# Moving the first twelve row-maximum score products of head 1 from the attention phase into the tail of the input-projection phase

A Trainium2 kernel in raw Bass, reviewed for correctness before it was run.

## The reference

~~~python
import numpy as np
import jax
import jax.numpy as jnp
def _softmax(x, axis=-1):
    return jax.nn.softmax(x, axis=axis)
def _gelu(x):
    return jax.nn.gelu(x, approximate=True)
def _silu(x):
    return jax.nn.silu(x)
def _sigmoid(x):
    return jax.nn.sigmoid(x)
def _layernorm(x, axis=-1, eps=1e-05):
    m = jnp.mean(x, axis=axis, keepdims=True)
    v = jnp.var(x, axis=axis, keepdims=True)
    return (x - m) / jnp.sqrt(v + eps)
def _scatter_add(tgt, idx, src, axis=0):
    return tgt.at[idx].add(src)
def _segment_sum(src, seg, n):
    return jax.ops.segment_sum(src, seg, n)
kernel_name = 'mk_prb_d1_jaxref_r4_80b870'
def setup_inputs(seed: int=0):
    np.random.seed(seed)
    _w = jnp.asarray
    def _L0_attn_setup():
        import jax, jax.numpy as jnp
        import numpy as np
        HEADS = 32
        key = jax.random.key(seed)
        ks = jax.random.split(key, 5)
        H = 1024
        B, S = (2, 512)
        w_scale = 1.0 / np.sqrt(H)
        return {'x': jax.random.normal(ks[0], (B, S, H), dtype=jnp.float32), 'attn_qkvw': jax.random.normal(ks[1], (H, 3 * H), dtype=jnp.float32) * w_scale, 'attn_qkvb': jax.random.normal(ks[2], (3 * H,), dtype=jnp.float32) * 0.02, 'attn_ow': jax.random.normal(ks[3], (H, H), dtype=jnp.float32) * w_scale, 'attn_ob': jax.random.normal(ks[4], (H,), dtype=jnp.float32) * 0.02}
    _L0_attn_in = _L0_attn_setup()
    def _L0_ffn_setup():
        import jax, jax.numpy as jnp
        import numpy as np
        IN_F = 1024
        OUT_F = 1024
        RANK = 8
        NUM_EXPERTS = 64
        TOP_K = 16
        ROUTER_DIM = 16
        ALPHA = 32
        SCALING = ALPHA / TOP_K
        BOTTLENECK = NUM_EXPERTS * RANK
        key = jax.random.key(seed)
        ks = jax.random.split(key, 5)
        x = jax.random.normal(ks[0], (4, 1024, IN_F), dtype=jnp.float32)
        bound_a = float(np.sqrt(6.0 / IN_F))
        A_w = jax.random.uniform(ks[1], (BOTTLENECK, IN_F), jnp.float32, -bound_a, bound_a)
        B_w = jax.random.normal(ks[2], (OUT_F, BOTTLENECK), dtype=jnp.float32) * 0.02
        Wq_w = jax.random.normal(ks[3], (ROUTER_DIM, IN_F), dtype=jnp.float32) * 0.02
        keys = jax.random.normal(ks[4], (NUM_EXPERTS, ROUTER_DIM), dtype=jnp.float32) * 0.01
        return {'x': x, 'A_w': A_w, 'B_w': B_w, 'Wq_w': Wq_w, 'keys': keys}
    _L0_ffn_in = _L0_ffn_setup()
    _d = {'L0_attn_x': _L0_attn_in['x'], 'L0_attn_attn_qkvw': _L0_attn_in['attn_qkvw'], 'L0_attn_attn_qkvb': _L0_attn_in['attn_qkvb'], 'L0_attn_attn_ow': _L0_attn_in['attn_ow'], 'L0_attn_attn_ob': _L0_attn_in['attn_ob'], 'L0_ffn_A_w': _L0_ffn_in['A_w'], 'L0_ffn_B_w': _L0_ffn_in['B_w'], 'L0_ffn_Wq_w': _L0_ffn_in['Wq_w'], 'L0_ffn_keys': _L0_ffn_in['keys']}
    _x0 = _d['L0_attn_x']
    _d['L0_attn_x'] = jax.random.normal(jax.random.fold_in(jax.random.key(seed), 1), (1, 2048, 1024), dtype=_x0.dtype)
    del _x0
    return _d
def reference(L0_attn_x, L0_attn_attn_qkvw, L0_attn_attn_qkvb, L0_attn_attn_ow, L0_attn_attn_ob, L0_ffn_A_w, L0_ffn_B_w, L0_ffn_Wq_w, L0_ffn_keys):
    def _L0_attn_ref(x, attn_qkvw, attn_qkvb, attn_ow, attn_ob):
        import jax, jax.numpy as jnp
        import numpy as np
        HEADS = 32
        B, S, H = x.shape
        hd = H // HEADS
        scale = 1.0 / np.sqrt(hd)
        qkv = x @ attn_qkvw + attn_qkvb
        qkv = qkv.reshape(B, S, 3, HEADS, hd)
        q = jnp.transpose(qkv[:, :, 0], (0, 2, 1, 3))
        k = jnp.transpose(qkv[:, :, 1], (0, 2, 1, 3))
        v = jnp.transpose(qkv[:, :, 2], (0, 2, 1, 3))
        scores = jnp.einsum('bhqd,bhkd->bhqk', q, k) * scale
        probs = jax.nn.softmax(scores, axis=-1)
        ctx = jnp.einsum('bhqk,bhkd->bhqd', probs, v)
        ctx = jnp.transpose(ctx, (0, 2, 1, 3)).reshape(B, S, H)
        return ctx @ attn_ow + attn_ob
    def _L0_ffn_ref(x, A_w, B_w, Wq_w, keys):
        import jax, jax.numpy as jnp
        import numpy as np
        IN_F = 1024
        OUT_F = 1024
        RANK = 8
        NUM_EXPERTS = 64
        TOP_K = 16
        ROUTER_DIM = 16
        ALPHA = 32
        SCALING = ALPHA / TOP_K
        BOTTLENECK = NUM_EXPERTS * RANK
        q = jnp.einsum('bsd,rd->bsr', x, Wq_w)
        scores = jnp.einsum('bsr,er->bse', q, keys)
        top_vals, top_idx = jax.lax.top_k(scores, TOP_K)
        top_w = jax.nn.softmax(top_vals, axis=-1)
        gate = jnp.sum(jax.nn.one_hot(top_idx, NUM_EXPERTS, dtype=top_w.dtype) * top_w[..., None], axis=-2)
        z = jnp.einsum('bsd,nd->bsn', x, A_w)
        z = z.reshape(*z.shape[:-1], NUM_EXPERTS, RANK)
        z_gated = (z * gate[..., None]).reshape(*z.shape[:-2], BOTTLENECK)
        out = jnp.einsum('bsn,on->bso', z_gated, B_w) * SCALING
        return out
    x = L0_attn_x
    xn = _layernorm(x, axis=-1)
    x = x + _L0_attn_ref(xn, L0_attn_attn_qkvw, L0_attn_attn_qkvb, L0_attn_attn_ow, L0_attn_attn_ob) + _L0_ffn_ref(xn, L0_ffn_A_w, L0_ffn_B_w, L0_ffn_Wq_w, L0_ffn_keys)
    return x
_drawn_inputs = setup_inputs
def setup_inputs(seed=0):
    import zlib
    import numpy as np
    out = dict(_drawn_inputs(seed))
    spreads = {}
    factors = {'L0_attn_attn_qkvb': 2.833, 'L0_attn_attn_ob': 2.885}
    for name, (base, spread) in spreads.items():
        noise = np.random.default_rng([zlib.crc32(name.encode()), seed]).standard_normal(out[name].shape)
        drawn = base * np.exp(spread * noise) if base else spread * noise
        out[name] = jnp.asarray(drawn.astype(out[name].dtype))
    for name, factor in factors.items():
        out[name] = (out[name] * factor).astype(out[name].dtype)
    return out
~~~

## The kernel before

This version passed the check below.

Parts that the change does not touch are left out, as marked.

~~~python
from contextlib import ExitStack
import concourse.bass as bass
from concourse import mybir
F32 = mybir.dt.float32
F32R = mybir.dt.float32r
ALU = mybir.AluOpType
ACT = mybir.ActivationFunctionType
AX_X = mybir.AxisListType.X
P = 128
T = 2048
D = 1024
HEADS = 32
HD = D // HEADS
SCALE = HD ** -0.5
EPS = 1e-5
KT = D // P
TT = T // P
NQ = 512
QB = T // NQ
CHUNK = NQ // P
EXPERTS = 64
RANK = 8
BOTTLENECK = EXPERTS * RANK
ROUTER = 16
SCALING = 2.0
LOWEST = -3.0e38
ROUTER_BLOCK = 0
QK_BLOCKS = 2 * D // P
Z_BLOCKS = BOTTLENECK // P
Z0 = 1 + QK_BLOCKS
BLOCKS = Z0 + Z_BLOCKS
WROW = KT * P + 1
WSLOT = (KT * P // HD + 1) * HD
V_TILES = 8
V_GROUPS = (D // NQ) * (TT // V_TILES)
V_STEPS = V_GROUPS * KT
V_SLOTS = 4
PACK = 3 * HD
BASE_TILE = 0
CHAIN_TILES = [3, 6, 9, 12, 14]
POOL_TILES = [1, 2, 4, 5, 7, 8, 10, 11, 13, 15]
POOL_ORDER = [2, 3, 4, 5, 6, 7, 8, 9, 10, 11, 12, 13, 15, 14]
LAST_CHAIN_TILES = [3, 6, 9]
LAST_POOL_TILES = [1, 2, 4, 5, 7, 8, 10]
LAST_POOL_ORDER = [2, 3, 4, 5, 6, 7, 8, 9, 10]
LAST_ONES_TILES = [11, 12, 13, 14, 15]
LAST = HEADS - 1
SLOTS = 3
RING = 8
LEAD = 4
TRANSPOSED_AT = TT - LEAD + 1
WIDE_FROM = (HEADS - 2, TT - LEAD)
SUMS_AT, RECIPROCAL_AT = 6, 9
OUT_KT = KT + Z_BLOCKS
READY_KT = OUT_KT - 1
FIRST_KT = 4
FLIP0_AT = (Z_BLOCKS - 1, 1)
EARLY = 6
def wait(eng, sem, value):
    if isinstance(value, int) and value <= 0:
        return
    eng.wait_ge(sem, value)
def project_inputs(nc, x, wcat, wv, vb, keys_t, qk_scr, v_scr, gate_scr, cz_scr, ehi, elo, stage, qk0, q12, k12, v01,
                   part_max0, z3_stored):
    with ExitStack() as ctx:
        def sb(name, shape, dt=F32):
            return ctx.enter_context(nc.sbuf_tensor(name, shape, dt))
        def sem(name):
            return ctx.enter_context(nc.semaphore(name))
        xhi = sb("xhi", [P, KT, T], F32R)
        xlo = sb("xlo", [P, KT, T], F32R)
        wraw = sb("wraw", [P, 2, WSLOT])
        whi = sb("whi", [P, 2, KT * P], F32R)
        wlo = sb("wlo", [P, 2, KT * P], F32R)
        ident = sb("ident", [P, P])
        keys = sb("keys", [2 * ROUTER, EXPERTS])
        vbias = v01[:, :, :, :].rearrange("p u t c -> p (u t c)")
        stats = sb("stats", [P, CHUNK, 2, 6])
        mv = sb("mv", [P, CHUNK, 2])
# ... lines 80 to 84 left out
        ps = ctx.enter_context(nc.psum_tensor("ps_a", [P, 8, NQ], F32))
# ... lines 86 to 133 left out
        rows1_done = sem("rows1_done")
        max0_ready = sem("max0_ready")
        max0_free = sem("max0_free")
        rowmax0_ready = sem("rowmax0_ready")
        flip0_ready = sem("flip0_ready")
        neg0_ready = sem("neg0_ready")
        negmax0_loaded = sem("negmax0_loaded")
        kq1_loaded = sem("kq1_loaded")
        v01_loaded = sem("v01_loaded")
        def quarter(blk, nb):
            return 4 * blk + nb + 1
        def product(blk, nb):
            return 2 * nb + blk + 1 if isinstance(blk, int) and blk < 2 else quarter(blk, nb)
        def hi_count(blk, nb):
            return 4 * blk + nb - 3
# ... lines 149 to 151 left out
        def v_step(n):
            return (KT - 1 + V_TILES) * (n // KT) + (n % KT + 1 if n % KT < KT - 1 else KT - 1 + V_TILES)
        def v_tile(g, j):
            return (KT - 1 + V_TILES) * g + KT + j
        def v_place(g):
            return divmod(g, TT // V_TILES)
        QK_STORED = 32 * QK_BLOCKS // 2
        V_STORED = 16 * V_GROUPS
        v_out = elo[:, :, :].rearrange("p u (v d) -> p (u v) d", v=CHUNK)
        w_router = whi[:, 0, 0:2 * KT * ROUTER].rearrange("p (k m) -> p k m", k=KT)
        raw_router = wraw[:, 0, 0:KT * P].rearrange("p (k m) -> p k m", m=P)
        def router_bank(c):
            return c + 1 if c < QB - 1 else 4
        def transposed(t):
            u = t % 2
            return ps[:, 4 + 2 * u:6 + 2 * u, :].rearrange("p b (k n) -> p (b k) n", n=P)
        def pair(i):
            return [(u, 2 * i + u + 1) for u in range(2)]
        qp0, kp0 = (qk0[:, u, :] for u in range(2))
        def maxima0(q):
            return [divmod(n, QB) for n in range(6 * (q - 2), min(6 * (q - 1), QB * TT))] if q >= 2 else []
        def bank0(t, b):
            return 4 + (QB * t + b) % 4
        block = ctx.enter_context(nc.Block())
        @block.sync
        def _(sp):
            def load_w(blk, slot):
                sp.dma_start(wraw[:, slot, 0:WROW], wcat[bass.ds(blk, 1), :, :].rearrange("a p n -> (a p) n")) \
                    .then_inc(w_loaded[slot], 16)
            def load_gates(b, u):
                for r in range(RANK):
                    sp.dma_start(gates[r::RANK, u, :], gate_scr[16 * b:16 * b + 16, :]) \
                        .then_inc(gates_loaded[u], 16)
            def store_qk(blk, u):
                row = (blk - 1) * P
                for part, ev in ((0, ehi), (1, elo)):
                    sp.dma_start(qk_scr[part, bass.ds(row, P), :], ev[:, u, :]).then_inc(stored[u], 16)
            for t in range(CHUNK):
                sp.dma_start(x_in[:, t, :], x[t * P:(t + 1) * P, :]).then_inc(x_loaded[t], 16)
# ... lines 191 to 252 left out
            for b in range(Z_BLOCKS - 1):
                blk, u = Z0 + b, b % 2
                sp.wait_ge(lo_done, quarter(blk, 3))
                for half in range(2):
                    c = slice(half * T // 2, (half + 1) * T // 2)
                    sp.dma_start(cz_scr[b * P:(b + 1) * P, c], elo[:, u, c]).then_inc(stored[u], 16)
                if blk + 2 < BLOCKS:
                    load_w(blk + 2, (u + 1) % 2)
                    load_gates(b + 2, u)
            def load_head_1(dst, row, parts):
                for r, hl in enumerate(parts):
                    sp.dma_start(dst[r * HD:(r + 1) * HD, 0, :].bitcast(F32), qk_scr[hl, row:row + HD, :]) \
                        .then_inc(kq1_loaded, 16)
            load_head_1(k12, D + HD, (0, 1, 0))
            sp.wait_ge(stored[0], QK_STORED + V_STORED + 32 * 2)
            load_head_1(q12, HD, (0, 0, 1))
            sp.wait_ge(neg0_ready, 1)
            sp.dma_start(qp0[PACK:PACK + 1, :].bitcast(F32), neg_max0[:, :]).then_inc(negmax0_loaded, 16)
            b, u = Z_BLOCKS - 1, (Z_BLOCKS - 1) % 2
            for nb in range(QB):
                c = slice(nb * NQ, (nb + 1) * NQ)
                sp.wait_ge(lo_done, quarter(Z0 + b, nb))
                sp.dma_start(cz_scr[b * P:(b + 1) * P, c], elo[:, u, c]).then_inc(z3_stored, 16)
            sp.wait_ge(v01_loaded, 16 * 2)
            sp.wait_ge(kq1_loaded, 16 * 6)
            sp.wait_ge(negmax0_loaded, 16)
            sp.wait_ge(stored[1], QK_STORED + V_STORED + 32)
        @block.gpsimd
        def _(pool):
# ... lines 282 to 297 left out
            for n in range(V_STEPS):
# ... lines 299 to 301 left out
                if n == KT:
                    for u in range(2):
                        pool.wait_ge(stored[u], QK_STORED)
                    pool.wait_ge(vlo_done, n + 1)
                    pool.memset(qk0[PACK:P, :, :].bitcast(F32), 0.0).then_inc(ones0_done, 1)
                    pool.wait_ge(ones0_done, 1)
                    pool.memset(kp0[PACK:PACK + 1, :].bitcast(F32), 1.0).then_inc(ones0_done, 1)
# ... lines 309 to 311 left out
            pool.wait_ge(wlo_done, BLOCKS)
            pool.wait_ge(lo_done, quarter(Z0 + Z_BLOCKS - 2, 3))
            pool.memset(k12[PACK:P, 0, :].bitcast(F32), 0.0).then_inc(rows1_done, 1)
            pool.wait_ge(rows1_done, 1)
            pool.memset(k12[PACK:PACK + 1, 0, :].bitcast(F32), 1.0).then_inc(rows1_done, 1)
            pool.wait_ge(rows1_done, 2)
            pool.wait_ge(stored[0], QK_STORED + V_STORED + 32 * 2)
            pool.memset(q12[PACK:P, 0, :].bitcast(F32), 0.0).then_inc(rows1_done, 1)
            pool.wait_ge(rows1_done, 3)
        @block.tensor
        def _(pe):
# ... lines 323 to 379 left out
            for t in range(TT):
                last = pe.matmul(ps[:, 6 + t // 8, (t % 8) * EXPERTS:(t % 8 + 1) * EXPERTS],
                                 qr_t[:, t * P:(t + 1) * P], keys[:, :], start=True, stop=True)
            last.then_inc(score_ready, 1)
            qk_block(1, 2)
# ... lines 385 to 392 left out
            for n in range(V_STEPS):
                g, k = divmod(n, KT)
                pe.wait_ge(vlo_done, n + 1)
                for j in range(V_TILES):
                    if k == 0 and g >= 1:
                        pe.wait_ge(v_taken, V_TILES * (g - 1) + j + 1)
                    elif k == 0 and j < QB:
                        pe.wait_ge(lo_done, quarter(Z0 - 1, j))
                    t = V_TILES * v_place(g)[1] + j
                    for i, (xx, w) in enumerate(((xhi, whi), (xlo, whi), (xhi, wlo))):
                        last = pe.matmul(ps[:, j, :], xx[:, k, t * P:(t + 1) * P], v_slot(w, n),
                                         start=(k == 0 and i == 0), stop=(k == KT - 1 and i == 2))
                    if k == KT - 1:
                        last.then_inc(v_ready, 1)
                if k < KT - 1:
                    last.then_inc(v_ready, 1)
            def maximum0(t, b):
                n = QB * t + b
                if n == 0:
                    pe.wait_ge(kq0_loaded, 16 * 6)
                    pe.wait_ge(ones0_done, 2)
                    pe.wait_ge(v_taken, V_TILES * V_GROUPS)
                wait(pe, max0_free, n - 3)
                pe.matmul(ps[:, bank0(t, b), :], qp0[:, t * P:(t + 1) * P], kp0[:, b * NQ:(b + 1) * NQ],
                          start=True, stop=True).then_inc(max0_ready, 1)
            for z in range(Z_BLOCKS):
                blk = Z0 + z
                pe.wait_ge(wlo_done, blk + 1)
                for nb in range(QB):
                    if z == 0:
                        pe.wait_ge(v_taken, V_TILES * (V_GROUPS - 1) + nb + 1)
                    else:
                        pe.wait_ge(lo_done, quarter(blk - 1, nb))
                    left0 = maxima0(QB * z + nb)
                    n = 0
                    for k in range(KT):
                        wk, tk = slice(k * P, (k + 1) * P), slice(nb * NQ, (nb + 1) * NQ)
                        for w, xx in ((whi, xhi), (whi, xlo), (wlo, xhi)):
                            last = pe.matmul(ps[:, nb, :], w[:, (z + 1) % 2, wk], xx[:, k, tk],
                                             start=(n == 0), stop=(n == 3 * KT - 1))
                            n += 1
                        if left0 and k in (0, 1, 3, 4, 5, 6):
                            maximum0(*left0.pop(0))
                        if (z, nb, k) == (*FLIP0_AT, KT // 2):
                            pe.wait_ge(rowmax0_ready, 1)
                            pe.wait_ge(max0_free, QB * TT)
                            pe.transpose(ps[0:TT, 4, 0:P], row_max0[:, :], ident[:, :]).then_inc(flip0_ready, 1)
                    last.then_inc(mm_ready, 1)
        @block.scalar
        def _(act):
            def round_w(blk, slot, loads):
                act.wait_ge(w_loaded[slot], 16 * loads)
                wait(act, mm_ready, product(blk - 2, 3) if not isinstance(blk, int) or blk >= 2 else 0)
                act.activation(whi[:, slot, :], wraw[:, slot, 0:KT * P], ACT.Copy).then_inc(whi_done, 1)
            def deviation(n):
                t = n % CHUNK
                act.wait_ge(var_ready, n + 1)
                act.activation(std[:, t, 0:1], mv[:, t, 1:2], ACT.Sqrt).then_inc(std_ready, 1)
            def normalise(n):
# ... lines 452 to 516 left out
        def _(dve):
# ... lines 518 to 591 left out
            before()
            done(dve.tensor_reduce(gsum[:, :, 0:1], sc, AX_X, ALU.add))
            before()
            done(dve.reciprocal(gsum[:, :, 1:2], gsum[:, :, 0:1]))
# ... lines 596 to 608 left out
            for n in range(V_GROUPS * V_TILES):
                g, j = divmod(n, V_TILES)
                half = v_place(g)[0]
                dve.wait_ge(v_ready, v_tile(g, j))
                dve.wait_ge(stored[j // CHUNK], QK_STORED + 16 * g)
                dve.tensor_tensor(v_out[:, j, :], ps[:, j, :], vbias[:, half * NQ:(half + 1) * NQ], ALU.add) \
                    .then_inc(v_taken, 1)
            for b in range(Z_BLOCKS):
                blk, u = Z0 + b, b % 2
                dve.wait_ge(stored[u], QK_STORED + V_STORED + 32 * (b // 2))
                dve.wait_ge(gates_loaded[u], 16 * RANK * (b // 2 + 1))
                for nb in range(QB):
                    for t, n in maxima0(QB * b + nb):
                        dve.wait_ge(max0_ready, QB * t + n + 1)
                        dve.tensor_reduce(part_max0[:, t, n:n + 1], ps[:, bank0(t, n), :], AX_X, ALU.max) \
                            .then_inc(max0_free, 1)
                    if (QB * TT - 1) in (QB * t + n for t, n in maxima0(QB * b + nb)):
                        dve.wait_ge(max0_free, QB * TT)
                        dve.tensor_reduce(row_max0[:, :], part_max0[:, :, :], AX_X, ALU.max).then_inc(rowmax0_ready, 1)
                    if (b, nb) == FLIP0_AT:
                        dve.wait_ge(flip0_ready, 1)
                        dve.tensor_scalar(neg_max0[:, :].bitcast(F32R), ps[0:TT, 4, 0:P], -1.0, None, ALU.mult) \
                            .then_inc(neg0_ready, 1)
                    c = slice(nb * NQ, (nb + 1) * NQ)
                    dve.wait_ge(mm_ready, quarter(blk, nb))
                    dve.tensor_tensor(elo[:, u, c], ps[:, nb, :], gates[:, u, c], ALU.mult).then_inc(lo_done, 1)
def attend(nc, qk_scr, v_scr, recip_scr, cz_scr, w2, w_early, early_loaded, qk0, q12, k12, v01, part_max0,
           z3_stored, craw, ready_loaded, tail):
    with ExitStack() as ctx:
        def sb(name, shape, dt=F32):
            return ctx.enter_context(nc.sbuf_tensor(name, shape, dt))
        def sem(name):
            return ctx.enter_context(nc.semaphore(name))
        kp = [qk0[:, 1, :], k12[:, 0, :], k12[:, 1, :]]
        qp = [qk0[:, 0, :], q12[:, 0, :], q12[:, 1, :]]
        vh = [v01[:, 0, :, :], v01[:, 1, :, :], sb("vh2", [P, TT, HD])]
        probs = [sb(f"probs{s}", [P, T]) for s in range(RING)]
        psum_p = [sb(f"psum_p{s}", [P, T]) for s in range(2)]
        psum_q = [sb(f"psum_q{s}", [P, T]) for s in range(2)]
        raw_last, sums_b, recip_b, sums_q, recip_q, last_spread = tail
        raw_ctx = [raw_last if s == LAST % 3 else sb(f"raw_ctx{s}", [P, NQ]) for s in range(3)]
        out_ctx = [sb(f"out_ctx{s}", [P, NQ]) for s in range(2)]
        ones = sb("ones", [P, HD])
        part_max = [part_max0, sb("part_max1", [P, TT, QB])]
        row_max = [sb(f"row_max{s}", [P, TT]) for s in range(2)]
        neg_max = [sb(f"neg_max{s}", [TT, P]) for s in range(2)]
        ident = sb("ident_b", [P, P])
        ps = ctx.enter_context(nc.psum_tensor("ps_b", [P, 8, NQ], F32))
        ST_BANKS, RING_BANKS = 3, 4
        RING_BANK, PV_BANK = 3, 7
        ident_done = sem("b_ident_done")
        ones_done = sem("ones_done")
        kq_loaded = [sem(f"kq_loaded{s}") for s in range(SLOTS)]
        v_loaded = [sem(f"v_loaded{s}") for s in range(SLOTS)]
        negmax_loaded = [sem(f"negmax_loaded{s}") for s in range(SLOTS)]
        st_ready = sem("st_ready")
        exp_done = sem("exp_done")
        pv_done = sem("pv_done")
        pool_done = sem("pool_done")
        cleared = sem("cleared")
        chained = [sem("chained0"), sem("chained1")]
        mx_ready = sem("mx_ready")
        mx_free = sem("mx_free")
        rowmax_ready = sem("rowmax_ready")
        neg_ready = sem("neg_ready")
        raw_done = sem("raw_done")
        sum_ready = sem("sum_ready")
        sums_taken = sem("sums_taken")
        sums_spread = sem("sums_spread")
        recip_done = sem("recip_done")
        recip_stored = sem("recip_stored")
        recip_loaded = sem("recip_loaded")
        ctx_ready = sem("ctx_ready")
        ctx_stored = [sem("ctx_stored0"), sem("ctx_stored1")]
        def loads(h):
            return h // SLOTS + (1 if h % SLOTS else 0)
        def kq_count(h):
            return 16 * (7 * (h // SLOTS) + (6 if h % SLOTS == 2 else 0))
        def v_count(h):
            return 16 * (h // SLOTS + (1 if h % SLOTS == 2 else 0))
        def maxima_at(h, t):
            if h == 0:
                first, count = (6 * (t - 1), 6) if t < 6 else (30 + 5 * (t - 6), 5)
                return [(1 + n // 64, n // QB % TT, n % QB) for n in range(first, first + count)] if t else []
            hn, tn = (h + 1, t + LEAD) if t + LEAD < TT else (h + 2, t + LEAD - TT)
            return [(hn, tn, b) for b in range(QB)] if hn < HEADS else []
        ring_order = []
        for h in range(HEADS):
            for t in range(TT):
                ring_order += [("max", *u) for u in maxima_at(h, t)]
                if t == SUMS_AT and h >= 1:
                    ring_order.append(("sum", h - 1, 0, 0))
                if t == TRANSPOSED_AT and h < LAST:
                    ring_order.append(("flip", h + 1, 0, 0))
        ring_order.append(("sum", LAST, 0, 0))
        ring_place = {u: n for n, u in enumerate(ring_order)}
        maxima_until, ready_until = [0], [0]
        for u in ring_order:
            maxima_until.append(maxima_until[-1] + (u[0] == "max"))
            ready_until.append(ready_until[-1] + (u[0] != "sum"))
        def ring_bank(u):
            if u == ("sum", LAST, 0, 0):
                u = ("sum", LAST - 1, 0, 0)
            return RING_BANK + ring_place[u] % RING_BANKS
        all_maxima = maxima_until[-1]
        unused = [RING_BANK + (ring_place["sum", LAST - 1, 0, 0] + i) % RING_BANKS for i in (1, 2)]
        first_wide = 4 * TT * WIDE_FROM[0] + 4 * WIDE_FROM[1]
        wide = [(first_wide + i) % ST_BANKS for i in range(ST_BANKS)] + unused
        def st_bank(n):
            if n < first_wide:
                return n % ST_BANKS
            return wide[(n - first_wide) % len(wide)]
        before_in_bank, last_in_bank = [], {}
        for n in range(4 * TT * HEADS):
            before_in_bank.append(last_in_bank.get(st_bank(n)))
            last_in_bank[st_bank(n)] = n
        def ready_count(u):
            return ready_until[ring_place[u] + 1]
        def wait_ring(eng, u):
            if u == ("sum", LAST, 0, 0):
                eng.wait_ge(sums_taken, LAST)
                return
# ... lines 731 to 734 left out
            if kind == "max":
                eng.wait_ge(mx_free, maxima_until[n + 1])
            elif kind == "sum":
                eng.wait_ge(sums_taken, h + 1)
# ... lines 739 to 765 left out
        def _(sp):
# ... lines 767 to 788 left out
            def invert_sums(h):
# ... lines 790 to 793 left out
                sp.wait_ge(recip_done, h + 1)
                sp.dma_start(recip_scr.rearrange("(p c) -> p c", p=P), recip_q[:, :]).then_inc(recip_stored, 16)
                sp.wait_ge(recip_stored, 16 * (h + 1))
                for b in range(QB):
                    sp.dma_start(recip_b[b * HD:(b + 1) * HD, :],
                                 recip_scr[b * NQ:(b + 1) * NQ].partition_broadcast(HD)).then_inc(recip_loaded, 16)
            def store_ctx(h):
                for b in range(QB):
# ... lines 802 to 804 left out
            def load_ready_rows():
                for s in range(2):
                    sp.wait_ge(ctx_stored[s], 16 * QB * (4 * (READY_KT - Z_BLOCKS) // 2))
                for u in range(2):
                    sp.dma_start(craw[:, u, 0:READY_KT, :],
                                 cz_scr[0:READY_KT * P, u * P:(u + 1) * P].rearrange("(k p) t -> p k t", p=P)) \
                        .then_inc(ready_loaded[u], 16)
            load_keys(2)
            sp.wait_ge(z3_stored, 16 * QB)
            load_queries(2)
            load_values(2)
            sp.dma_start(w_early[:, :, :], w2[0:EARLY * P, :].rearrange("(k p) n -> p k n", p=P)) \
                .then_inc(early_loaded, 16)
            for h in range(HEADS):
                if h >= 1:
# ... lines 820 to 842 left out
        def _(pool):
# ... lines 844 to 852 left out
            pool.wait_ge(ones_done, 3)
            pool.wait_ge(z3_stored, 16 * QB)
            pool.memset(qp[2][PACK:P, :].bitcast(F32), 0.0).then_inc(ones_done, 1)
            pool.wait_ge(ones_done, 4)
            def add(h, t):
# ... lines 858 to 864 left out
                first = acc if n > 1 else tile(h, pool_tiles(h)[0])
                pool.tensor_tensor(acc[:, :], first[:, :], tile(h, t)[:, :], ALU.add).then_inc(pool_done, 1)
            def normalise(h):
                pool.wait_ge(raw_done, h + 1)
# ... lines 869 to 891 left out
        def _(pe):
            def scores_t(h, t, b):
# ... lines 894 to 897 left out
                elif n >= ST_BANKS:
                    pe.wait_ge(mx_free, all_maxima)
                pe.matmul(ps[:, st_bank(n), :], kp[s][:, t * P:(t + 1) * P],
                          qp[s][:, b * NQ:(b + 1) * NQ], start=True, stop=True).then_inc(st_ready, 1)
            def scores(hn, tn, b):
                s = hn % SLOTS
# ... lines 904 to 909 left out
                pe.matmul(ps[:, ring_bank(u), :], qp[s][:, tn * P:(tn + 1) * P],
                          kp[s][:, b * NQ:(b + 1) * NQ], start=True, stop=True).then_inc(mx_ready, 1)
            def transpose_max(h):
                u = ("flip", h, 0, 0)
# ... lines 914 to 917 left out
                pe.transpose(ps[0:TT, ring_bank(u), 0:P], row_max[h % 2][:, :], ident[:, :]).then_inc(mx_ready, 1)
            def values(h, t):
                pe.wait_ge(exp_done, 64 * h + 4 * t + 4)
                if t == 0:
# ... lines 922 to 932 left out
            def sums(h):
# ... lines 934 to 937 left out
                pe.wait_ge(pool_done, pool_count(h, POOL_TILES[-1]))
                sum_of(ring_bank(u), psum_p[h % 2], False, True).then_inc(sum_ready, 1)
            def last_sums(t):
                u = ("sum", LAST, 0, 0)
# ... lines 942 to 979 left out
            pe.wait_ge(pool_done, pool_count(LAST, LAST_POOL_TILES[-1]))
            sum_of(bank, psum_p[LAST % 2], False, True).then_inc(sum_ready, 1)
        @block.scalar
        def _(act):
# ... lines 984 to 987 left out
            def take_sums(h):
                act.wait_ge(sum_ready, h + 1)
                wait(act, sums_spread, 16 * QB * h)
                act.activation(sums_b[:, :], ps[:, ring_bank(("sum", h, 0, 0)), :], ACT.Copy).then_inc(sums_taken, 1)
            def wait_tile(h, t):
                if based(h, t):
# ... lines 994 to 1003 left out
            for h in range(HEADS):
                for t in range(TT):
                    wait_tile(h, t)
                    for b in range(QB):
                        n = 64 * h + 4 * t + b
                        act.wait_ge(st_ready, n + 1)
                        act.activation(tile(h, t)[:, b * NQ:(b + 1) * NQ], ps[:, st_bank(n), :],
                                       ACT.Exp, scale=SCALE).then_inc(exp_done, 1)
                    if t == 0 and h >= 1:
                        take_raw(h - 1)
                    if t == SUMS_AT and h >= 1:
                        take_sums(h - 1)
            take_raw(LAST)
            take_sums(LAST)
        @block.vector
        def _(dve):
            def take_max(hn, tn, b):
                u = ("max", hn, tn, b)
                dve.wait_ge(mx_ready, ready_count(u))
                dve.tensor_reduce(part_max[hn % 2][:, tn, b:b + 1], ps[:, ring_bank(u), :], AX_X, ALU.max) \
                    .then_inc(mx_free, 1)
            def take_transposed(h):
                u = ("flip", h, 0, 0)
                if h >= 3:
                    dve.wait_ge(negmax_loaded[(h - 2) % SLOTS], 16 * loads(h - 2))
                dve.wait_ge(mx_ready, ready_count(u))
                dve.tensor_scalar(neg_max[h % 2][:, :].bitcast(F32R), ps[0:TT, ring_bank(u), 0:P], -1.0, None,
                                  ALU.mult).then_inc(neg_ready, 1)
            def reciprocal(h):
                dve.wait_ge(sums_spread, 16 * QB * (h + 1))
                wait(dve, recip_stored, 16 * h)
                dve.reciprocal(recip_q[:, :], sums_q[:, :]).then_inc(recip_done, 1)
            def row_maxima(h):
                dve.wait_ge(mx_free, 64 * h)
                dve.tensor_reduce(row_max[h % 2][:, :], part_max[h % 2][:, :, :], AX_X, ALU.max) \
                    .then_inc(rowmax_ready, 1)
            for h in range(HEADS):
                for t in range(TT):
                    for u in maxima_at(h, t):
                        take_max(*u)
                    if t == RECIPROCAL_AT and h >= 1:
                        reciprocal(h - 1)
                    if (h + 1, TT - 1, QB - 1) in maxima_at(h, t):
                        row_maxima(h + 1)
                    if t == TRANSPOSED_AT and h < LAST:
                        take_transposed(h + 1)
def project_output(nc, x, w2, bias, cz_scr, w_early, early_loaded, ehi, chi, clo, ob, w_last, v01, recip_scr, craw,
                   ready_loaded, tail, out):
    with ExitStack() as ctx:
        def sb(name, shape, dt=F32):
            return ctx.enter_context(nc.sbuf_tensor(name, shape, dt))
        def sem(name):
            return ctx.enter_context(nc.semaphore(name))
        whi = sb("w2hi", [P, OUT_KT, D], F32R)
        wlo = sb("w2lo", [P, OUT_KT, D], F32R)
        w_late = sb("w2_late", [P, OUT_KT - EARLY - 2, D])
        raw_last, sums_b, recip_b, sums_q, recip_q, last_spread = tail
        xt, res = (ehi[:, i, :].rearrange("p (u d) -> p u d", u=2) for i in range(2))
        ps = ctx.enter_context(nc.psum_tensor("ps_c", [P, 8, NQ], F32))
# ... lines 1063 to 1079 left out
        PIECES = {0: [(0, FIRST_KT), (FIRST_KT, READY_KT), (READY_KT, OUT_KT)], 1: [(0, READY_KT), (READY_KT, OUT_KT)]}
# ... lines 1081 to 1094 left out
        def _(sp):
# ... lines 1096 to 1100 left out
            def load_w(k):
                sp.dma_start(raw_w(k), w2[k * P:(k + 1) * P, :]).then_inc(w_loaded[k - EARLY], 16)
            for k in range(EARLY, EARLY + 3):
                load_w(k)
            sp.wait_ge(last_recip, 1)
            sp.dma_start(recip_scr.rearrange("(p c) -> p c", p=P), recip_q[:, :]).then_inc(last_recip_stored, 16)
            load_w(EARLY + 3)
            sp.wait_ge(last_recip_stored, 16)
            for b in range(QB):
                sp.dma_start(recip_b[b * HD:(b + 1) * HD, :],
                             recip_scr[b * NQ:(b + 1) * NQ].partition_broadcast(HD)).then_inc(last_recip_loaded, 16)
            for k in range(EARLY + 4, OUT_KT):
                load_w(k)
# ... lines 1114 to 1148 left out
        def _(pe):
            def tile(i, u, first=False):
                if not first:
                    pe.wait_ge(chi_done, 2 * i + u + 1)
# ... lines 1153 to 1176 left out
        def _(act):
            def split(i, u):
                act.wait_ge(c_loaded[u], 16 * (i + 1))
                wait(act, mm_ready, 2 * i + u - 1)
                act.activation(chi[:, u, :, :], craw[:, u, :, :], ACT.Copy).then_inc(chi_done, 1)
            def split_piece(u, piece):
                k0, k1 = PIECES[u][piece]
                act.wait_ge(ready_loaded[u] if k1 <= READY_KT else c_loaded[u], 16)
                act.activation(chi[:, u, k0:k1, :], craw[:, u, k0:k1, :], ACT.Copy) \
                    .then_inc(piece_done(u, piece, chi_part, chi_done)[0], 1)
            def split_w(k):
                act.wait_ge(early_loaded if k < EARLY else w_loaded[k - EARLY], 16)
                act.activation(whi[:, k, :], raw_w(k), ACT.Copy).then_inc(whi_done, 1)
            split_piece(0, 0)
# ... lines 1191 to 1242 left out
def build(nc, x, wcat, wv, vb, keys_t, w2, bias, out):
    qk_scr = nc.dram_tensor("qk_scr", [2, 2 * D, T], F32, kind="Internal").ap()
    v_scr = nc.dram_tensor("v_scr", [T, D], F32, kind="Internal").ap()
    gate_scr = nc.dram_tensor("gate_scr", [EXPERTS, T], F32, kind="Internal").ap()
    recip_scr = nc.dram_tensor("recip_scr", [T], F32, kind="Internal").ap()
    cz_scr = nc.dram_tensor("cz_scr", [D + BOTTLENECK, T], F32, kind="Internal").ap()
    with ExitStack() as ctx:
        ctx.enter_context(nc.sbuf_tensor("lead_in", [P, HD], F32))
        with nc.sbuf_tensor("ehi", [P, 2, T], F32) as ehi:
            pass
        qk0 = ctx.enter_context(nc.sbuf_tensor("qk0", [P, 2, T], F32R))
        with nc.sbuf_tensor("elo", [P, 2, T], F32) as elo:
            pass
        with ExitStack() as reuse:
            chi = reuse.enter_context(nc.sbuf_tensor("chi", [P, 2, OUT_KT, P], F32R))
            ob = reuse.enter_context(nc.sbuf_tensor("ob", [P, D], F32))
        q12 = ctx.enter_context(nc.sbuf_tensor("q12", [P, 2, T], F32R))
        with nc.sbuf_tensor("stage", [P, 2 * T], F32) as stage:
            pass
        with ExitStack() as reuse:
            clo = reuse.enter_context(nc.sbuf_tensor("clo", [P, 2, OUT_KT, P], F32R))
            w_last = reuse.enter_context(nc.sbuf_tensor("w2_last", [P, D], F32))
        k12 = ctx.enter_context(nc.sbuf_tensor("k12", [P, 2, T], F32R))
        v01 = ctx.enter_context(nc.sbuf_tensor("v01", [P, 2, TT, HD], F32))
        z3_stored = ctx.enter_context(nc.semaphore("z3_stored"))
        part_max0 = ctx.enter_context(nc.sbuf_tensor("part_max0", [P, TT, QB], F32))
        project_inputs(nc, x, wcat, wv, vb, keys_t, qk_scr, v_scr, gate_scr, cz_scr, ehi, elo, stage, qk0, q12, k12, v01,
                       part_max0, z3_stored)
        w_early = ctx.enter_context(nc.sbuf_tensor("w2_early", [P, EARLY, D], F32))
        early_loaded = ctx.enter_context(nc.semaphore("early_loaded"))
        craw = ctx.enter_context(nc.sbuf_tensor("craw", [P, 2, OUT_KT, P], F32))
        ready_loaded = [ctx.enter_context(nc.semaphore(f"ready_loaded{u}")) for u in range(2)]
        tail = [ctx.enter_context(nc.sbuf_tensor(n, [P, w], F32))
                for n, w in (("raw_last", NQ), ("sums_b", NQ), ("recip_b", NQ), ("sums_q", HD), ("recip_q", HD))]
        tail[-2:] = [q[:, 0:T // P] for q in tail[-2:]]
        tail.append(ctx.enter_context(nc.semaphore("last_spread")))
        attend(nc, qk_scr, v_scr, recip_scr, cz_scr, w2, w_early, early_loaded, qk0, q12, k12, v01, part_max0,
               z3_stored, craw, ready_loaded, tail)
        project_output(nc, x, w2, bias, cz_scr, w_early, early_loaded, ehi, chi, clo, ob, w_last, v01, recip_scr, craw,
                       ready_loaded, tail, out)
def kernel(**inputs):
    import numpy as np
    import concourse.bacc as bacc
    from concourse.bass_utils import run_bass_kernel_spmd
    x = np.ascontiguousarray(inputs["L0_attn_x"]).reshape(T, D)
    qkvw = np.asarray(inputs["L0_attn_attn_qkvw"])
    qkvb = np.asarray(inputs["L0_attn_attn_qkvb"])
    router = np.zeros((D, P), np.float32)
    router[:, :ROUTER] = np.asarray(inputs["L0_ffn_Wq_w"]).T
    cols = np.concatenate([router, qkvw[:, :2 * D], np.asarray(inputs["L0_ffn_A_w"]).T], axis=1)
    wcat = np.zeros((BLOCKS, P, WROW), np.float32)
    wcat[:, :, :KT * P] = cols.reshape(KT, P, BLOCKS, P).transpose(2, 1, 0, 3).reshape(BLOCKS, P, KT * P)
    wcat[1:Z0, :, KT * P] = qkvb[:2 * D].reshape(Z0 - 1, P)
    arrays = {
# ... lines 1297 to 1300 left out
        "keys_t": np.tile(np.asarray(inputs["L0_ffn_keys"]).T, (2, 1)),
        "w2": np.concatenate([np.asarray(inputs["L0_ffn_B_w"]).T, np.asarray(inputs["L0_attn_attn_ow"])], axis=0),
        "bias": np.ascontiguousarray(inputs["L0_attn_attn_ob"]),
    }
    nc = bacc.Bacc("TRN2", target_bir_lowering=False, num_devices=1)
    aps = [nc.dram_tensor(n, a.shape, F32, kind="ExternalInput").ap() for n, a in arrays.items()]
    out = nc.dram_tensor("out", [T, D], F32, kind="ExternalOutput").ap()
# ... lines 1308 to 1311 left out
~~~

## The change

The row maxima of head 1 were all computed during head 0 of `attend`, on top of that head's own work. This version issues the first `NEXT` = 12 of those products in the last two quarters of the Z projection, using PSUM banks 4 to 7, which head 0's maxima have finished with. The partial maxima go into `part_max1`, which is now allocated outside both phases. `maxima_at` and `row_maxima` are adjusted so that `attend` continues at the thirteenth unit with a lighter, more even schedule.

~~~diff
--- before.py
+++ after.py
@@ -54,15 +54,17 @@
 OUT_KT = KT + Z_BLOCKS
 READY_KT = OUT_KT - 1
 FIRST_KT = 4
 FLIP0_AT = (Z_BLOCKS - 1, 1)
+NEXT_AT = {QB * Z_BLOCKS - 2: (3, 4, 5, 6), QB * Z_BLOCKS - 1: tuple(range(KT))}
+NEXT = sum(len(v) for v in NEXT_AT.values())
 EARLY = 6
 def wait(eng, sem, value):
     if isinstance(value, int) and value <= 0:
         return
     eng.wait_ge(sem, value)
 def project_inputs(nc, x, wcat, wv, vb, keys_t, qk_scr, v_scr, gate_scr, cz_scr, ehi, elo, stage, qk0, q12, k12, v01,
-                   part_max0, z3_stored):
+                   part_max0, part_max1, z3_stored):
     with ExitStack() as ctx:
         def sb(name, shape, dt=F32):
             return ctx.enter_context(nc.sbuf_tensor(name, shape, dt))
         def sem(name):
@@ -169,8 +171,11 @@
             return [(u, 2 * i + u + 1) for u in range(2)]
         qp0, kp0 = (qk0[:, u, :] for u in range(2))
         def maxima0(q):
             return [divmod(n, QB) for n in range(6 * (q - 2), min(6 * (q - 1), QB * TT))] if q >= 2 else []
+        def next_maxima(q):
+            first = sum(len(v) for p, v in NEXT_AT.items() if p < q)
+            return [divmod(n, QB) for n in range(first, first + len(NEXT_AT.get(q, ())))]
         def bank0(t, b):
             return 4 + (QB * t + b) % 4
         block = ctx.enter_context(nc.Block())
         @block.sync
@@ -414,8 +419,17 @@
                     pe.wait_ge(v_taken, V_TILES * V_GROUPS)
                 wait(pe, max0_free, n - 3)
                 pe.matmul(ps[:, bank0(t, b), :], qp0[:, t * P:(t + 1) * P], kp0[:, b * NQ:(b + 1) * NQ],
                           start=True, stop=True).then_inc(max0_ready, 1)
+            def maximum1(t, b):
+                n = QB * t + b
+                if n == 0:
+                    pe.wait_ge(neg0_ready, 1)
+                    pe.wait_ge(kq1_loaded, 16 * 6)
+                    pe.wait_ge(rows1_done, 3)
+                pe.wait_ge(max0_free, QB * TT + n - 3)
+                pe.matmul(ps[:, bank0(t, b), :], q12[:, 0, t * P:(t + 1) * P], k12[:, 0, b * NQ:(b + 1) * NQ],
+                          start=True, stop=True).then_inc(max0_ready, 1)
             for z in range(Z_BLOCKS):
                 blk = Z0 + z
                 pe.wait_ge(wlo_done, blk + 1)
                 for nb in range(QB):
@@ -423,8 +437,9 @@
                         pe.wait_ge(v_taken, V_TILES * (V_GROUPS - 1) + nb + 1)
                     else:
                         pe.wait_ge(lo_done, quarter(blk - 1, nb))
                     left0 = maxima0(QB * z + nb)
+                    left1 = next_maxima(QB * z + nb)
                     n = 0
                     for k in range(KT):
                         wk, tk = slice(k * P, (k + 1) * P), slice(nb * NQ, (nb + 1) * NQ)
                         for w, xx in ((whi, xhi), (whi, xlo), (wlo, xhi)):
@@ -432,8 +447,10 @@
                                              start=(n == 0), stop=(n == 3 * KT - 1))
                             n += 1
                         if left0 and k in (0, 1, 3, 4, 5, 6):
                             maximum0(*left0.pop(0))
+                        if left1 and k in NEXT_AT[QB * z + nb]:
+                            maximum1(*left1.pop(0))
                         if (z, nb, k) == (*FLIP0_AT, KT // 2):
                             pe.wait_ge(rowmax0_ready, 1)
                             pe.wait_ge(max0_free, QB * TT)
                             pe.transpose(ps[0:TT, 4, 0:P], row_max0[:, :], ident[:, :]).then_inc(flip0_ready, 1)
@@ -621,8 +638,12 @@
                     for t, n in maxima0(QB * b + nb):
                         dve.wait_ge(max0_ready, QB * t + n + 1)
                         dve.tensor_reduce(part_max0[:, t, n:n + 1], ps[:, bank0(t, n), :], AX_X, ALU.max) \
                             .then_inc(max0_free, 1)
+                    for t, n in next_maxima(QB * b + nb):
+                        dve.wait_ge(max0_ready, QB * TT + QB * t + n + 1)
+                        dve.tensor_reduce(part_max1[:, t, n:n + 1], ps[:, bank0(t, n), :], AX_X, ALU.max) \
+                            .then_inc(max0_free, 1)
                     if (QB * TT - 1) in (QB * t + n for t, n in maxima0(QB * b + nb)):
                         dve.wait_ge(max0_free, QB * TT)
                         dve.tensor_reduce(row_max0[:, :], part_max0[:, :, :], AX_X, ALU.max).then_inc(rowmax0_ready, 1)
                     if (b, nb) == FLIP0_AT:
@@ -632,9 +653,9 @@
                     c = slice(nb * NQ, (nb + 1) * NQ)
                     dve.wait_ge(mm_ready, quarter(blk, nb))
                     dve.tensor_tensor(elo[:, u, c], ps[:, nb, :], gates[:, u, c], ALU.mult).then_inc(lo_done, 1)
 def attend(nc, qk_scr, v_scr, recip_scr, cz_scr, w2, w_early, early_loaded, qk0, q12, k12, v01, part_max0,
-           z3_stored, craw, ready_loaded, tail):
+           part_max1, z3_stored, craw, ready_loaded, tail):
     with ExitStack() as ctx:
         def sb(name, shape, dt=F32):
             return ctx.enter_context(nc.sbuf_tensor(name, shape, dt))
         def sem(name):
@@ -648,9 +669,9 @@
         raw_last, sums_b, recip_b, sums_q, recip_q, last_spread = tail
         raw_ctx = [raw_last if s == LAST % 3 else sb(f"raw_ctx{s}", [P, NQ]) for s in range(3)]
         out_ctx = [sb(f"out_ctx{s}", [P, NQ]) for s in range(2)]
         ones = sb("ones", [P, HD])
-        part_max = [part_max0, sb("part_max1", [P, TT, QB])]
+        part_max = [part_max0, part_max1]
         row_max = [sb(f"row_max{s}", [P, TT]) for s in range(2)]
         neg_max = [sb(f"neg_max{s}", [TT, P]) for s in range(2)]
         ident = sb("ident_b", [P, P])
         ps = ctx.enter_context(nc.psum_tensor("ps_b", [P, 8, NQ], F32))
@@ -687,10 +708,11 @@
         def v_count(h):
             return 16 * (h // SLOTS + (1 if h % SLOTS == 2 else 0))
         def maxima_at(h, t):
             if h == 0:
-                first, count = (6 * (t - 1), 6) if t < 6 else (30 + 5 * (t - 6), 5)
-                return [(1 + n // 64, n // QB % TT, n % QB) for n in range(first, first + count)] if t else []
+                more = QB * LEAD - NEXT
+                first = NEXT + QB * t + min(max(t - 1, 0), more)
+                return [(1 + n // 64, n // QB % TT, n % QB) for n in range(first, first + QB + (1 <= t <= more))]
             hn, tn = (h + 1, t + LEAD) if t + LEAD < TT else (h + 2, t + LEAD - TT)
             return [(hn, tn, b) for b in range(QB)] if hn < HEADS else []
         ring_order = []
         for h in range(HEADS):
@@ -1033,9 +1055,9 @@
                 dve.wait_ge(sums_spread, 16 * QB * (h + 1))
                 wait(dve, recip_stored, 16 * h)
                 dve.reciprocal(recip_q[:, :], sums_q[:, :]).then_inc(recip_done, 1)
             def row_maxima(h):
-                dve.wait_ge(mx_free, 64 * h)
+                dve.wait_ge(mx_free, QB * TT * h - NEXT)
                 dve.tensor_reduce(row_max[h % 2][:, :], part_max[h % 2][:, :, :], AX_X, ALU.max) \
                     .then_inc(rowmax_ready, 1)
             for h in range(HEADS):
                 for t in range(TT):
@@ -1265,19 +1287,20 @@
         k12 = ctx.enter_context(nc.sbuf_tensor("k12", [P, 2, T], F32R))
         v01 = ctx.enter_context(nc.sbuf_tensor("v01", [P, 2, TT, HD], F32))
         z3_stored = ctx.enter_context(nc.semaphore("z3_stored"))
         part_max0 = ctx.enter_context(nc.sbuf_tensor("part_max0", [P, TT, QB], F32))
+        part_max1 = ctx.enter_context(nc.sbuf_tensor("part_max1", [P, TT, QB], F32))
         project_inputs(nc, x, wcat, wv, vb, keys_t, qk_scr, v_scr, gate_scr, cz_scr, ehi, elo, stage, qk0, q12, k12, v01,
-                       part_max0, z3_stored)
+                       part_max0, part_max1, z3_stored)
         w_early = ctx.enter_context(nc.sbuf_tensor("w2_early", [P, EARLY, D], F32))
         early_loaded = ctx.enter_context(nc.semaphore("early_loaded"))
         craw = ctx.enter_context(nc.sbuf_tensor("craw", [P, 2, OUT_KT, P], F32))
         ready_loaded = [ctx.enter_context(nc.semaphore(f"ready_loaded{u}")) for u in range(2)]
         tail = [ctx.enter_context(nc.sbuf_tensor(n, [P, w], F32))
                 for n, w in (("raw_last", NQ), ("sums_b", NQ), ("recip_b", NQ), ("sums_q", HD), ("recip_q", HD))]
         tail[-2:] = [q[:, 0:T // P] for q in tail[-2:]]
         tail.append(ctx.enter_context(nc.semaphore("last_spread")))
-        attend(nc, qk_scr, v_scr, recip_scr, cz_scr, w2, w_early, early_loaded, qk0, q12, k12, v01, part_max0,
+        attend(nc, qk_scr, v_scr, recip_scr, cz_scr, w2, w_early, early_loaded, qk0, q12, k12, v01, part_max0, part_max1,
                z3_stored, craw, ready_loaded, tail)
         project_output(nc, x, w2, bias, cz_scr, w_early, early_loaded, ehi, chi, clo, ob, w_last, v01, recip_scr, craw,
                        ready_loaded, tail, out)
 def kernel(**inputs):
~~~

## The check

The check is the build for the chip, then a run in the instruction-level simulator with its race detector on. The run must end, and the outputs must be finite and agree with the reference within bounds. The ways it can end:

A. it passes
B. a data race: two accesses to the same memory (SBUF, PSUM or DRAM) that nothing orders, a PSUM bank conflict among them
C. a semaphore race: a wait that different increments can meet, or an increment or clear that is not ordered with a wait and can change what the wait sees
D. deadlock or hang: instructions wait on each other for ever, whether the build finds the cycle, the simulator stops, or the run times out
E. NaN or inf turns up in an output or on the way
F. wrong values: finite, but they differ from the reference by more than the check allows
G. a read of memory that was never written or still holds another tile's data, or an access out of bounds
H. the build refuses the kernel: no space, an operand or instruction that the hardware rules do not allow, or a check of the builder such as low-precision accumulation
I. the chip stops the program with an error

## The review, before the run

**Operands of `maximum1`.** `q12[:, 0, :]` lies over `elo[:, 0, :]`, and `k12[:, 0, :]` lies over the first half of `stage`. The quarters concerned are q=14 and q=15, both z=3, where DVE uses `u = 1`. The head-1 loads and memsets of half 0 already happened here, after block 2's `lo_done` and `stored[0]`. PE waits `kq1_loaded, 16 * 6` (all six DMAs) and `rows1_done, 3` (all three memsets). Rows 0–95 and 96–127 are therefore written. Row `PACK` of q is still zero, so these are unshifted scores, as in `scores`.

**PSUM banks.** `maxima0` ends at q=12 with n=63. The transpose at q=13 writes bank 4, and `neg0_ready` says DVE has read it. Unit 0 takes bank 4 after that wait. PE had already waited `max0_free, QB * TT` before the transpose, so banks 5 to 7 are free. From unit 4 on, `QB * TT + n - 3` means that the reduce of unit n−4 is done: unit 4 needs 65, unit 11 needs 72. The Z groups stay in banks 2 and 3, so nothing shares a bank with an open accumulation group.

**Counts.** `next_maxima(14)` is 0..3 and `next_maxima(15)` is 4..11, matching the 4 and 8 values of k. `max0_ready` reaches 76 and DVE's last wait is 64+11+1 = 76. At k=7 the increment of `mm_ready` is still attached to `last`, the Z matmul.

**Deadlock.** PE at q=14 waits for `neg0_ready`, produced by DVE in q=13 before that quarter's `mm_ready` wait. The loads and memsets need only block 2 to be complete. In q=15, units 8 to 11 need reduces 4 to 7, which DVE runs before waiting for `quarter(blk, 3)`. There is no cycle.

**Schedule in `attend`.** `more` = 4.
- t=0 gives 12..15.
- t=1..4 give five each, 16..35.
- t=5..15 give four each, 36..79.

The sequence has no gap or repeat. Unit 63 falls at t=11, before the flip at t=13. Head 2's units 64..79 fall at t=12..15. `row_maxima(1)` waits 52 = 64−12 and `row_maxima(2)` waits 116 = 52+64. `ring_place`, `ready_until` and `all_maxima` are derived from the same list. Dropping twelve units leaves later ring positions unchanged modulo 4, so `unused` and `wide` keep their banks. The PE loop that consumes `maxima_at` is not shown, but t=0 now looks like the four-unit steps of later heads.

**`part_max1`.** The projection writes t=0..2 and `attend` writes t=3..15, so the full reduce reads no unwritten column.

**Space.** The tensor costs 256 bytes more per partition in the first and last phases; `attend` is unchanged. `project_output` goes from about 211,584 to 211,840 bytes by the visible allocations. `project_inputs` lands near 212,500, allowing for the likely hidden small ones. The Trainium skill's SBUF page gives about 208 KiB usable. It fits, with little room.

**Least trusted place.** The last four reduces raise `max0_free` to 73..76 and nobody waits for those values. They read banks 4 to 7 and write `part_max1[:, 2, :]`. In `attend`, PE writes ring banks 3 to 6 at t=0 with no ring wait, and `row_maxima(1)` waits only on `mx_free`. The Trainium skill's VectorE page warns that a same-engine read-after-write needs a semaphore. The reduces precede the final `tensor_tensor(elo...)` in DVE's queue, and SP waits for that one's `lo_done` before leaving the block. The end of the block is also an all-engine barrier that drains each engine. The same boundary already protects the reuse of `ps_a` as `ps_b` and of `xhi` as later buffers. This closes the suspicion.

**Numerics.** These are the same products and the same maxima.

Chances: A 81%, B 6%, C 2%, D 4%, E 1%, F 1%, G 1%, H 4%, I 0%.

Forecast: A

## The result

The version passed the check. It also gave the right result on a Trainium2 chip.

## An earlier try

An earlier version of this change deadlocked:

~~~text
DeadlockException: Deadlock detected!
simulate(): machine quiescent with 35 timeline(s) still parked — deadlock:
  core 0 I-17592: parked on SemWait { wait: SyncWait { sync_type: semaphore, id: 172, ant_name: Some("st_ready"), wait_mode: sem_ge_imm, wait_value: Some(54), wait_reg: None }, receive_overhead_ns: 8 }
  core 0 I-17594: parked on DeviceAcquire { device: Engine { engine: Activation, component: WAIT_STAGE }, role: OTHER, parts: DeviceParts { mask: 65535, mode: 0 } }
  core 0 I-17596: parked on DeviceAcquire { device: Engine { engine: Activation, component: WAIT_STAGE }, role: OTHER, parts: DeviceParts { mask: 65535, mode: 0 } }
  core 0 I-17599: parked on DeviceAcquire { device: Engine { engine: Activation, component: WAIT_STAGE }, role: OTHER, parts: DeviceParts { mask: 65535, mode: 0 } }
  core 0 I-22840: parked on SemWait { wait: SyncWait { sync_type: semaphore, id: 180, ant_name: Some("mx_free"), wait_mode: sem_ge_imm, wait_value: Some(64), wait_reg: None }, receive_overhead_ns: 7 }
  core 0 I-22842: parked on DeviceAcquire { device: Engine { engine: DVE, component: WAIT_STAGE }, role: OTHER, parts: DeviceParts { mask: 65535, mode: 0 } }
[cut]
~~~

From that version to this one:

~~~diff
--- before.py
+++ after.py
@@ -1050,19 +1050,19 @@
                     dve.wait_ge(negmax_loaded[(h - 2) % SLOTS], 16 * loads(h - 2))
                 dve.wait_ge(mx_ready, ready_count(u))
                 dve.tensor_scalar(neg_max[h % 2][:, :].bitcast(F32R), ps[0:TT, ring_bank(u), 0:P], -1.0, None,
                                   ALU.mult).then_inc(neg_ready, 1)
             def reciprocal(h):
                 dve.wait_ge(sums_spread, 16 * QB * (h + 1))
                 wait(dve, recip_stored, 16 * h)
                 dve.reciprocal(recip_q[:, :], sums_q[:, :]).then_inc(recip_done, 1)
             def row_maxima(h):
-                dve.wait_ge(mx_free, 64 * h)
+                dve.wait_ge(mx_free, QB * TT * h - NEXT)
                 dve.tensor_reduce(row_max[h % 2][:, :], part_max[h % 2][:, :, :], AX_X, ALU.max) \
                     .then_inc(rowmax_ready, 1)
             for h in range(HEADS):
                 for t in range(TT):
                     for u in maxima_at(h, t):
                         take_max(*u)
                     if t == RECIPROCAL_AT and h >= 1:
                         reciprocal(h - 1)
                     if (h + 1, TT - 1, QB - 1) in maxima_at(h, t):
~~~

## Why

**The earlier try fixes the decisive line.** It differs from this version only in `row_maxima`, which waited `dve.wait_ge(mx_free, 64 * h)`. The only increment of `mx_free` in the printed code is in `take_max`, on DVE. `attend` now starts at unit `NEXT` = 12. Head 0 takes units 12..15 at t=0, five units per trip at t=1..4 (16..35), and four per trip from t=5. Unit 63 therefore falls at t=11, and `row_maxima(1)` follows in the same trip. By then `take_max` has raised `mx_free` 64−12 = 52 times.

In code order the waiter comes first. DVE reaches the wait for 64 at t=11. Increments 53 to 64 come from units 64 to 75, which DVE takes at t=12..14, later in the same queue. DVE waits for itself. The message shows this as `mx_free` with `wait_value: Some(64)`, with a DVE instruction held at its wait stage behind it.

ScalarE is parked on `st_ready` at 54. By `act.wait_ge(st_ready, n + 1)` that is n = 53 = 4·13+1, so h=0, t=13, b=1. PE had stopped supplying scores. PE's own parked line is cut, so the wait that stopped it is not shown.

With `QB * TT * h - NEXT` the wait is 52 for head 1 and 116 for head 2, the number of the last partial maximum each reduce needs. One less would leave the last `part_max` write unordered with the reduce that reads it (not run).

**The first twelve columns.** `max0_ready` and `max0_free` run on from 64. DVE waits for `QB * TT + QB * t + n + 1`, at most 76, and PE supplies 4 + 8 = 12 products. `pe.wait_ge(max0_free, QB * TT + n - 3)` makes unit 4 wait for the reduce of unit 0 in the same bank, and so on up to 72. Without the offset `QB * TT` in the waits of units 4 to 11, these units could overwrite banks before their reduces (not run).

**Bank 4 after the transpose.** The transpose writes `ps[0:TT, 4, 0:P]`, and DVE reads it into `neg_max0`. That read does not raise `max0_free`, so the count wait does not cover it. `pe.wait_ge(neg0_ready, 1)` does. Without it, unit 0 could overwrite bank 4 while it is being read (not run).

**Operands.** `kq1_loaded, 16 * 6` covers six DMAs and `rows1_done, 3` covers three memsets. Together they fill rows 0 to 127 of `q12[:, 0, :]` and `k12[:, 0, :]`. Row `PACK` of q is zero at this point, so the scores are unshifted.

**Crossing the phase.** Units 8 to 11 raise `max0_free` to 73..76, and no printed wait asks for these values. DVE issues their reduces before the last `elo` product, and SP waits for that product's `lo_done`. The race detector reported nothing over the whole run.

**What is not settled.** No run leaves out `neg0_ready`, `kq1_loaded` or `rows1_done`, so the need for each rests on the code. PE's loop in `attend` is left out above. The runs give no timing, so whether the change saves time is not shown.

## On a chip

This version also gave the right result on the chip, so what stays open is whether every run's timing is as kind. The Trainium skill's page on PSUM says that colliding accesses to one bank and quadrant can return wrong data, near the edge of the overlap even without an error. Banks 4 to 7 therefore rest on the semaphore waits in the code, not on one good run.

## The review in hindsight

The forecast was right. The step that decided it was the count "`row_maxima(1)` waits 52 = 64−12 and `row_maxima(2)` waits 116 = 52+64", together with "Unit 63 falls at t=11". The two wait counts are what the earlier try got wrong; its schedule, with unit 63 at t=11, was the same.

The review gave that count one sentence and put its least trust in the phase boundary instead. It did not say that the producer and the waiter of `mx_free` are the same engine, so that a value too high hangs at once and one too low loses the ordering.

One support was weaker than it sounds. "The end of the block is also an all-engine barrier that drains each engine" is stated with no line to show it. The other half of that argument, SP's wait on the last `lo_done` behind DVE's reduces, can be read in the code. The byte totals under Space are given without their working; that the kernel fits is settled by the build.

## What to carry to other kernels

When part of a loop's work moves to an earlier phase that counts it on another semaphore, find every absolute count left in the old phase, subtract what moved from each one that included it, and check what now orders the moved work with its readers. Where the waiting engine is also the only one that increments, count the increments that stand before the wait in its own queue; a larger value never arrives. The earlier try hung on one such constant while every derived list was already right.
